# A change to a kernel

A Trainium2 kernel in raw Bass. Each change is traced through the code before it is run; then its result is given, and at the end why.

## The inputs

From the reference program:

~~~python
kernel_name = 'mk_xattn_ffn_d1_seqx_r4_9c85bd'
~~~

The reference program's inputs, by name, type and shape:

~~~text
x: float32 [8, 512, 256]
ctx_1024: float32 [8, 512, 256]
L0_xattn_Wq: float32 [256, 256]
L0_xattn_Wkv: float32 [256, 512]
L0_xattn_Wo: float32 [256, 256]
L0_xattn_rel_bias: float32 [32, 16]
L0_ffn_gate_weight: float32 [32, 256]
L0_ffn_e_score_correction_bias: float32 [32]
L0_ffn_experts_gate_up: float32 [32, 256, 256]
L0_ffn_experts_down: float32 [32, 256, 128]
L0_ffn_shared_gate_w: float32 [256, 256]
L0_ffn_shared_up_w: float32 [256, 256]
L0_ffn_shared_down_w: float32 [256, 256]
~~~

## The kernel

This version passes the check below. Parts that the changes do not touch are left out, as marked.

~~~python
import numpy as np
import concourse.bass as bass
import concourse.mybir as mybir
from contextlib import ExitStack
F32 = mybir.dt.float32
BF16 = mybir.dt.bfloat16
I32 = mybir.dt.int32
U32 = mybir.dt.uint32
ALU = mybir.AluOpType
ACT = mybir.ActivationFunctionType
X = mybir.AxisListType.X
P = 128
B, S, E = 8, 512, 256
H, D = 16, 16
TB = S // P
# ... lines 16 to 27 stand in the diff
ROW_FAR = KQ + 3
# ... lines 29 to 34 stand in the diff
FI, SI = 128, 256
REG = B * S + P
PADS = NE * REG
ROWW = E + 2 * NE
TILES = 224
NY = TOPK * B * S
SENT = -1e30
class Count:
    def __init__(self, sem, per=1, ahead=2):
        self.sem, self.per, self.ahead = sem, per, ahead
    def value(self, n, part=None):
        return (n + self.ahead) * self.per + (self.per if part is None else part)
def stand_alone(eng, passed):
    eng.sem_inc(passed, 1)
def build(nc, a, out):
    ctx = ExitStack()
    counts = []
    def sem(name):
        return ctx.enter_context(nc.semaphore(name))
    def count(name, per=1, ahead=2):
        c = Count(sem(name), per, ahead)
        counts.append(c)
        return c
    def dram(name, shape, dt):
        return nc.dram_tensor(name, shape, dt, kind="Internal").ap()
    with ctx:
# ... lines 61 to 67 stand in the diff
            x1=dram("x1", [B, P, TB, E], F32),
            slots=dram("slots", [PADS + P, ROWW], F32),
            tiletab=dram("tiletab", [3, P, 2], I32),
            y=dram("y", [NY, E], F32),
        )
        passed = sem("passed")
        c1, c2 = project_counts(count, sem), attend_counts(count, sem)
        c3, c4, c5 = route_counts(count, sem), expert_counts(count, sem), combine_counts(count, sem)
        with ExitStack() as held:
            ident = held.enter_context(nc.sbuf_tensor("ident", [P, P], F32))
            identb = held.enter_context(nc.sbuf_tensor("identb", [P, P], BF16))
# ... lines 79 to 91 stand in the diff
    def __init__(self, es, nc, a, sc, sem, ident, identb, banks, small, diagonals, rest, parts):
        def sb(name, shape, dt=F32):
            return es.enter_context(nc.sbuf_tensor("tb_" + name, shape, dt))
        self.a, self.sc, self.ident, self.identb = a, sc, ident, identb
        self.loaded, self.dve, self.pe, self.act, self.out = (sem("tb_" + n) for n in ("loaded", "dve", "pe", "act", "out"))
# ... lines 97 to 104 stand in the diff
        for dst, src in ((self.ident, "eye"), (self.rel, "rel_bias"), (self.oh_diag, "onehot_diag"), (self.oh_far, "onehot_far"),
                         (self.krows32, "krows")):
            sp.dma_start(dst[:, :], self.a[src]).then_inc(self.loaded, 16)
# ... lines 108 to 115 stand in the diff
                         self.fparts[:, p, :].rearrange("h (k s) -> h k s", k=TB)).then_inc(self.out, 16)
        sp.dma_start(sc["krows"], self.krows16[:, :]).then_inc(self.out, 16)
    def less_max(self, v):
        dve = self.dve
        v.wait_ge(self.loaded, 80)
        v.tensor_copy(self.identb[:, :], self.ident[:, :]).then_inc(dve, 1)
        v.reduce_max(self.relmax[:, :], self.rel[:, :], X).then_inc(dve, 1)
        v.wait_ge(dve, 2)
# ... lines 124 to 136 stand in the diff
        v.wait_ge(dve, FAR_READ)
        v.tensor_copy(fparts[:, 1, :], frest[:, 0, :]).then_inc(dve, 1)
        v.wait_ge(dve, FAR_READ + 1)
        v.tensor_sub(frest[:, 1, :], frest[:, 0, :], fparts[:, 1, :]).then_inc(dve, 1)
        v.wait_ge(dve, FAR_READ + 2)
        v.tensor_copy(fparts[:, 2, :], frest[:, 1, :]).then_inc(dve, 1)
        v.tensor_copy(self.krows16[:, :], self.krows32[:, :]).then_inc(dve, 1)
    def exp_diagonals(self, s):
        s.wait_ge(self.pe, 2)
        s.activation(self.ediag[:, :], self.pd, ACT.Exp).then_inc(self.act, 1)
    def products(self, t):
        t.wait_ge(self.dve, 3)
        t.transpose(self.pt, self.frest[:, 0, 0:BUCKETS], self.ident[0:H, 0:H]).then_inc(self.pe, 1)
        t.wait_ge(self.dve, 4)
        t.matmul(self.pd, self.relT[:, :], self.oh_diag[:, :], start=True, stop=True).then_inc(self.pe, 1)
# ... lines 152 to 158 stand in the diff
        weights=sem("pr_weights"), near_in=sem("pr_near_in"), half=sem("pr_half"),
        x_in=[count(f"pr_x_in{u}", 16) for u in range(2)], c_in=[count(f"pr_c_in{u}", 16) for u in range(2)],
        parts_out=[count(f"pr_parts_out{u}", 16) for u in range(2)], v_out=[count(f"pr_v_out{u}", 16) for u in range(2)],
        stats=count("pr_stats", 8), rstd=count("pr_rstd", 2), xn=count("pr_xn", TB),
        tp=count("pr_tp", 2), xnT=count("pr_xnT", 2), mm=count("pr_mm", 4), part1=count("pr_part1", 4),
# ... lines 164 to 170 stand in the diff
        wq = es.enter_context(nc.sbuf_tensor("wq", [P, EC, E], F32))
        wkv = es.enter_context(nc.sbuf_tensor("wkv", [P, EC, 2 * E], F32))
        half = es.enter_context(nc.sbuf_tensor("half", [P, TB], F32))
        x, xn, xnT, cT = pair("x", [P, TB, E]), pair("xn", [P, TB, E]), pair("xnT", [P, EC, S]), pair("cT", [P, EC, S])
        st, mv, var, rstd = pair("st", [P, TB, 6]), pair("mv", [P, TB, 2]), pair("var", [P, TB]), pair("rstd", [P, TB])
        parts, vt, rest = pair("parts", [P, 4, 3, S], BF16), pair("vt", [P, H // 4, TB, 4 * D]), pair("rest", [P, S])
# ... lines 177 to 183 stand in the diff
        parts_d = sc["parts"].rearrange("b k (m p) t s -> b p (k m) (t s)", p=P)
        @block.sync
        def _(sp):
            def load_x(n, u):
                sp.dma_start(x[u][:, :, :], x_rows[bass.ds(n, 1)].rearrange("o p t e -> (o p) t e")).then_inc(c["x_in"][u].sem, 16)
            def load_c(n, u):
                sp.dma_start(cT[u][:, :, :], cT_cols[bass.ds(n, 1)].rearrange("o p c s -> (o p) c s")).then_inc(c["c_in"][u].sem, 16)
            def step(n, u, last):
# ... lines 192 to 195 left out
                sp.dma_start(parts_d[bass.ds(n, 1)].rearrange("o p w s -> (o p) w s"),
                             parts[u][:, :, :, :].rearrange("p w t s -> p w (t s)")).then_inc(c["parts_out"][u].sem, 16)
                sp.wait_ge(c["v"].sem, c["v"].value(n))
                sp.dma_start(sc["v"][bass.ds(n, 1)].rearrange("o p g k w -> (o p) g k w"), vt[u][:, :, :, :]).then_inc(c["v_out"][u].sem, 16)
                if not last:
                    load_c(n + 2, u)
            for k in counts:
                if k.ahead:
                    sp.sem_inc(k.sem, k.ahead * k.per)
            tables.load(sp)
            load_x(0, 0)
            sp.dma_start(wq[:, :, :], a["wq"].rearrange("(c p) e -> p c e", p=P)).then_inc(c["weights"], 16)
            sp.dma_start(wkv[:, :, :], a["wkv"].rearrange("(c p) e -> p c e", p=P)).then_inc(c["weights"], 16)
            load_c(0, 0)
            load_x(1, 1)
            load_c(1, 1)
            tables.store(sp)
# ... lines 213 to 220 stand in the diff
            step(B - 1, 1, True)
# ... lines 222 to 228 stand in the diff
        @block.gpsimd
        def _(g):
            g.memset(half[:, :], -0.5).then_inc(c["half"], 1)
            g.wait_ge(c["half"], 1)
            def body(n, u):
                g.wait_ge(c["stats"].sem, c["stats"].value(n))
                stand_alone(g, passed)
# ... lines 236 to 242 left out
        def _(v):
            def stats(n, u, it):
# ... lines 245 to 247 left out
                for t in range(TB):
                    v.bn_stats(st[u][:, t, :], x[u][:, t, :]).then_inc(c["stats"].sem, 1)
                v.wait_ge(c["stats"].sem, c["stats"].value(n, TB))
                stand_alone(v, passed)
                for t in range(TB):
                    v.bn_aggr(mv[u][:, t, :], st[u][:, t, :]).then_inc(c["stats"].sem, 1)
            def normalise(n, u):
                v.wait_ge(c["rstd"].sem, c["rstd"].value(n))
                v.wait_ge(c["tp"].sem, c["tp"].value(n - 2))
# ... lines 257 to 259 left out
            def split(n, u, it, last):
                v.wait_ge(c["parts_out"][u].sem, c["parts_out"][u].value(it - 1))
                for w in range(4 + 1):
                    if w < 4:
                        v.wait_ge(c["part1"].sem, c["part1"].value(n, w + 1))
                        v.wait_ge(c["part3"].sem, c["part3"].value(n, w - 1))
                        v.tensor_sub(rest[w % 2][:, :], qk[w][:, :], parts[u][:, w, 0, :]).then_inc(c["rest"].sem, 1)
                    if w >= 1:
                        v.wait_ge(c["part2"].sem, c["part2"].value(n, w))
                        v.tensor_sub(parts[u][:, w - 1, 2, :], rest[(w - 1) % 2][:, :], parts[u][:, w - 1, 1, :]).then_inc(c["part3"].sem, 1)
                    if w == 2 and not last:
# ... lines 271 to 276 stand in the diff
                if not last:
                    stats(n + 1, 1 - u, it + u)
                split(n, u, it, last)
            with v.Fori(0, B // 2 - 1) as it:
                for u in range(2):
# ... lines 282 to 285 left out
        def _(s):
            def xnT_out(n, u):
                for i in range(EC):
                    s.wait_ge(c["tp"].sem, c["tp"].value(n, i + 1))
                    s.wait_ge(c["mm"].sem, c["mm"].value(n - 2, 2))
                    s.copy(xnT[u][:, i, :], tp[i][:, :]).then_inc(c["xnT"].sem, 1)
            def body(n, u, it, last):
                s.wait_ge(c["parts_out"][u].sem, c["parts_out"][u].value(it - 1))
                for w in range(4 + 1):
                    if w < 4:
                        s.wait_ge(c["mm"].sem, c["mm"].value(n, w + 1))
                        s.copy(parts[u][:, w, 0, :], qk[w][:, :]).then_inc(c["part1"].sem, 1)
                    if w >= 1:
                        s.wait_ge(c["rest"].sem, c["rest"].value(n, w))
                        s.copy(parts[u][:, w - 1, 1, :], rest[(w - 1) % 2][:, :]).then_inc(c["part2"].sem, 1)
                s.wait_ge(c["v_out"][u].sem, c["v_out"][u].value(it - 1))
                for i in range(2):
                    s.wait_ge(c["vmm"].sem, c["vmm"].value(n, i + 1))
                    s.copy(vt[u][:, :, 2 * i:2 * i + 2, :],
                           vp[i][:, :, :].rearrange("p k (g w) -> p g k w", w=4 * D)).then_inc(c["v"].sem, 1)
                if not last:
                    xnT_out(n + 1, 1 - u)
            tables.exp_diagonals(s)
# ... lines 309 to 315 left out
        def _(t_):
            def transposes(n, u):
                for i in range(EC):
                    t_.wait_ge(c["xn"].sem, c["xn"].value(n))
                    t_.wait_ge(c["xnT"].sem, c["xnT"].value(n - 1, i + 1))
                    for t in range(TB):
                        last = t_.transpose(tp[i][:, t * P:(t + 1) * P], xn[u][:, t, i * P:(i + 1) * P], ident[:, :])
                    last.then_inc(c["tp"].sem, 1)
            def body(n, u, it, last):
                for w in range(4):
# ... lines 326 to 330 left out
                    t_.wait_ge(c["rest"].sem, c["rest"].value(n - 1, w + 1))
                    for i in range(EC):
                        lhsT = wq[:, i, m * P:(m + 1) * P] if w < 2 else wkv[:, i, m * P:(m + 1) * P]
                        rhs = xnT[u][:, i, :] if w < 2 else cT[u][:, i, :]
                        mm = t_.matmul(qk[w][:, :], lhsT, rhs, start=(i == 0), stop=(i == EC - 1))
                    mm.then_inc(c["mm"].sem, 1)
                for k2 in range(2):
                    t_.wait_ge(c["v"].sem, c["v"].value(n - 1, k2 + 1))
                    for k in range(2):
                        kb = 2 * k2 + k
                        for i in range(EC):
                            mm = t_.matmul(vp[k2][:, k, :], cT[u][:, i, kb * P:(kb + 1) * P], wkv[:, i, E:2 * E],
                                           start=(i == 0), stop=(i == EC - 1))
                    mm.then_inc(c["vmm"].sem, 1)
# ... lines 345 to 352 stand in the diff
                for u in range(2):
                    body(it * 2 + u, u, it, False)
            body(B - 2, 0, B // 2 - 1, False)
            body(B - 1, 1, B // 2 - 1, True)
def attend_counts(count, sem):
    return dict(
        once=sem("at_once"), rows=sem("at_rows"),
        stack=[count(f"at_stack{i}", 16 * 2 * len(TERMS)) for i in range(2)], res=count("at_res", 16), x1_out=count("at_x1_out", 16),
# ... lines 361 to 367 stand in the diff
NH2 = NS // 2
CATCH_UP = 4
def score_tiles(k, first):
    if not first:
        return [(1, 2 * k), (1, 2 * k + 1)]
    if k < CATCH_UP:
        return [(0, NS - 4 * (CATCH_UP - k) + i) for i in range(4)]
    if k < CH // 2:
        return [(1, j) for j in range(*(NH2 * (k + i - CATCH_UP) // (CH // 2 - CATCH_UP) for i in range(2)))]
    return [(1, 2 * k), (1, 2 * k + 1)]
AT_MAX, AT_MAX_BACK = CH // 2 - 1, CH // 2 + 2
def second_half_at(first):
    return (CATCH_UP, CATCH_UP + 1, CATCH_UP + 2) if first else (0, 2, 3)
# ... lines 381 to 386 left out
RT_FIRST = CH - RT_SCATTER
TAIL_O, TAIL_ON, TAIL_COUNT, TAIL_WO, TAIL_STATS, TAIL_XN, TAIL_XT, TAIL_LG = 1, (3, 4), 5, (6, 7), 8, 10, (11, 12), 13
TAIL_CHOOSE_ON, TAIL_CHOOSE, TAIL_CHOOSE_STEPS, TAIL_COUNT_LAST = {0: 4, 1: 3, 2: 2, 3: 2}, range(14, 18), 4, 18
def load_stacks(sp, sc, qs, ks, loaded, n, odd, half):
    heads = slice(H // 2 * half, H // 2 * (half + 1))
    for i, (qi, ki) in enumerate(TERMS):
        for k, dst, part in ((0, qs, qi), (1, ks, ki)):
            src = sc["parts"][bass.ds(n, 1), k, heads.start * D:heads.stop * D, part, :].rearrange("o (h d) s -> (o d) h s", d=D)
            sp.dma_start(dst[i * D:(i + 1) * D, odd, heads, :], src).then_inc(loaded[half].sem, 16)
def near_range(kb):
    lo, hi = kb * P + NEAR_LO, kb * P + NEAR_LO + NEAR_W
    return max(lo, 0), min(hi, S), max(lo, 0) - lo
def route_counts(count, sem):
    return dict(
        once=sem("rt_once"), init=sem("rt_init"), end=sem("rt_end"), pads=sem("rt_pads"), padrow=sem("rt_padrow"),
        tab=sem("rt_tab"), tiles=sem("rt_tiles"), dummy=sem("rt_dummy"), base_out=count("rt_base_out", 16),
        scat=[count(f"rt_scat{u}", 16 * TB * TOPK, 0) for u in range(2)],
        shift=count("rt_shift"), stats=count("rt_stats", 8), rstd=count("rt_rstd", 2), xn=count("rt_xn", TB), tp=count("rt_tp", 2),
        xT=count("rt_xT", 2), lg=count("rt_lg"), ex=count("rt_ex", 2), r=count("rt_r", R_STEPS),
        cnt=count("rt_cnt"), up=count("rt_up", 2), silu=count("rt_silu", 2), h=count("rt_h", 4),
        dn=count("rt_dn", 2), base=count("rt_base", 2),
    )
R_SELECTED = 23
R_CHOSEN = 27
# ... lines 411 to 417 stand in the diff
        def rt(name, shape, dt=F32):
            return es.enter_context(nc.sbuf_tensor("rt_" + name, shape, dt))
        def pair(name, shape, dt=F32):
            return [rt(f"{name}{u}", shape, dt) for u in range(2)]
        def ps(name, shape, dt=F32):
            return es.enter_context(nc.psum_tensor("at_" + name, shape, dt))
        wo = sb("wo", [P, EC, E])
# ... lines 425 to 433 stand in the diff
        gate, wsh, wsd = rt("gate", [P, EC, NE]), rt("wsh", [P, EC, 2 * SI]), rt("wsd", [P, SI // P, E])
        ebias, regions = rt("ebias", [P, NE]), rt("regions", [P, NE])
        before, ones = rt("before", [P, P], BF16), rt("ones", [P, P], BF16)
        before32, half = rt("before32", [P, P]), rt("half", [P, TB])
        rows, slots = pair("rows", [P, TB, ROWW]), pair("slots", [P, TB, TOPK], U32)
        pairs = [b[:, :, E:ROWW].rearrange("p t (e c) -> p t e c", c=2) for b in rows]
        rows_i = [b[:, :, :, 1].bitcast(I32) for b in pairs]
        xT = [acc[:, n, :, :].rearrange("p t (c q) -> p c t q", c=EC) for n in range(B)]
        nmean = rt("nmean", [P, TB])
        st, mv, var, rstd = rt("st", [P, TB, 6]), rt("mv", [P, TB, 2]), rt("var", [P, TB]), rt("rstd", [P, TB])
        ex, sig, sfc = rt("ex", [P, TB, NE]), rt("sig", [P, TB, NE]), rt("sfc", [P, TB, NE])
# ... lines 445 to 454 left out
        index, ind, ind2 = rt("index", [P, 2]), rt("ind", [P, 2, NE]), rt("ind2", [P, 2, NE])
        ring = rt("ring", [P, YR])
        num, start, tab_i = rt("num", [P, 2]), rt("start", [P, 2]), rt("tab_i", [P, 3, 2], I32)
        sp_ = [ps(f"s{i}", [P, S]) for i in range(3)]
        st_ = [ps(f"st{i}", [P, S]) for i in range(3)]
        op = ps("o", [P, S])
# ... lines 461 to 465 left out
        up, down = [(st_[0], st_[1]), (st_[2], sp_[0])], [b[:, :].rearrange("p (t e) -> p t e", e=E) for b in sp_[1:3]]
        block = es.enter_context(nc.Block())
# ... lines 468 to 472 left out
        def pad(eng, experts):
            with eng.Fori(experts.start // 4, experts.stop // 4) as e4:
                for e in range(4):
                    at = eng.value_load(padidx[0:1, bass.ds(e4 * 4 + e, 1)], min_val=0, max_val=PADS - P)
                    eng.dma_start(sc["slots"][bass.ds(at, P), :], padrow[:, :]).then_inc(r["pads"], 16)
        @block.sync
        def _(sp):
            def maxima(n, i):
# ... lines 481 to 484 left out
                sp.dma_start(qs[ROW_MAX:ROW_FAR, n % 2, H // 2 * i:H // 2 * (i + 1), :].rearrange("t h s -> t (h s)"),
# ... lines 486 to 497 left out
            load_stacks(sp, sc, qs, ks, c["stack"], 0, 0, 1)
            maxima(0, 0)
            load_stacks(sp, sc, qs, ks, c["stack"], 1, 1, 0)
            for dst_, src in ((gate, a["gateT"].rearrange("(c p) e -> p c e", p=P)), (wsh, a["shared"]), (wsd, a["shared_dn"]),
                              (ebias, a["ebias"].to_broadcast([P, NE])),
                              (regions, a["regions"]), (before32, a["before"])):
                sp.dma_start(dst_[tuple(slice(None) for _ in dst_.shape)], src).then_inc(r["once"], 16)
            for n in range(B):
# ... lines 506 to 509 left out
                if n + 1 < B:
                    sp.wait_ge(c["st"].sem, c["st"].value(n - 1))
                    load_stacks(sp, sc, qs, ks, c["stack"], n + 1, (n + 1) % 2, 1)
# ... lines 513 to 515 left out
                if n + 2 < B:
                    sp.wait_ge(c["st"].sem, c["st"].value(n, CH))
                    load_stacks(sp, sc, qs, ks, c["stack"], n + 2, n % 2, 0)
                if n + 1 < B:
                    maxima(n + 1, 0)
            sp.wait_ge(c["st"].sem, c["st"].value(B - 1))
            sp.wait_ge(c["mul"].sem, c["mul"].value(B - 1))
            for i in range(B):
                part = slice(i * (NE // B * WE), (i + 1) * (NE // B * WE))
                if i == B - 2:
                    sp.wait_ge(c["onp"].sem, c["onp"].value(B - 1))
                sp.dma_start(weights[:, part], a["experts"][:, part]).then_inc(weights_in, 16)
# ... lines 528 to 534 left out
            sp.dma_start(tiles[:, :, :], sc["tiletab"].rearrange("w p c -> (w p c)").rearrange("(o w i) -> o w i", o=1, w=3)).then_inc(r["tiles"], 16)
            pad(sp, range(NE // 2, NE))
            sp.wait_ge(c["x1_out"].sem, c["x1_out"].value(B - 1))
            sp.wait_ge(r["tiles"], 16)
# ... lines 539 to 541 left out
        def _(v):
# ... lines 543 to 560 left out
            def divide(n, g):
                v.wait_ge(c["op"].sem, c["op"].value(n, g + 1))
                heads = mp[:, :, :].rearrange("p t (h w) -> p t h w", w=VW)
                v.wait_ge(c["on"].sem, c["on"].value(n, g))
# ... lines 565 to 567 left out
                v.tensor_tensor(on[:, :, 4 * g * D:4 * (g + 1) * D].rearrange("p t (h d) -> p t h d", d=D), heads[:, :, :, 0:D],
                                rc[:, :, :].rearrange("p t (h o) -> p t h o", o=1).to_broadcast([P, TB, 4, D]), ALU.mult).then_inc(c["on"].sem, 1)
            def add_residual(n, i):
# ... lines 571 to 574 left out
                v.tensor_add(half_, mp[:, :, :].rearrange("p a b -> p (a b)").rearrange("p (t e) -> p t e", e=E), half_).then_inc(c["x1"].sem, 1)
            def stats(b, tiles_):
# ... lines 577 to 579 left out
                for t in tiles_:
                    v.bn_stats(st[:, t, :], x1[b % 2][:, t, :]).then_inc(r["stats"].sem, 1)
            def aggregate(b):
                v.wait_ge(r["stats"].sem, r["stats"].value(b, TB))
                stand_alone(v, passed)
                for t in range(TB):
                    v.bn_aggr(mv[:, t, :], st[:, t, :]).then_inc(r["stats"].sem, 1)
# ... lines 587 to 597 left out
            def choose(b):
# ... lines 599 to 609 left out
                v.wait_ge(r["ex"].sem, r["ex"].value(b))
# ... lines 611 to 659 left out
            def tables():
# ... lines 661 to 696 left out
            def batch(n):
                first, last = n == 0, n == B - 1
# ... lines 699 to 766 left out
        def _(s):
            def exp(n, k):
                s.wait_ge(c["pv"].sem, c["pv"].value(n, (k - 4) // 2 + 1))
                for j in range(2):
                    m = 2 * k + j
                    s.wait_ge(c["st"].sem, c["st"].value(n, m + 1))
                    s.activation(pr[k % 4][:, j, :], st_[m % 3][:, :], ACT.Exp).then_inc(c["ex"].sem, 1)
            def o_out(n, g):
                s.wait_ge(c["pv"].sem, c["pv"].value(n, 4 * g + 4))
                s.wait_ge(c["op"].sem, c["op"].value(n, g - 1))
                s.copy(o_sb[g % 2][:, :], op[:, :]).then_inc(c["o"].sem, 1)
# ... lines 778 to 789 left out
            def normalise(b, t):
# ... lines 791 to 794 left out
                s.activation(rows[b % 2][:, t, 0:E], x1[b % 2][:, t, :], ACT.Identity, bias=nmean[:, t:t + 1],
                             scale=rstd[:, t:t + 1]).then_inc(r["xn"].sem, 1)
            def xT_out(b, i):
                s.wait_ge(r["tp"].sem, r["tp"].value(b, i + 1))
                s.copy(xT[b][:, i, :, :], mp[:, :, :]).then_inc(r["xT"].sem, 1)
            def logits_exp(b):
                s.wait_ge(r["lg"].sem, r["lg"].value(b))
                s.wait_ge(r["r"].sem, r["r"].value(b - 1, 1))
                s.activation(ex[:, :, :], m_lg, ACT.Exp, scale=-1.0).then_inc(r["ex"].sem, 1)
                s.wait_ge(r["ex"].sem, r["ex"].value(b, 1))
                s.add(ex[:, :, :], ex[:, :, :], 1.0).then_inc(r["ex"].sem, 1)
# ... lines 806 to 809 left out
            def shared_out(b, i):
                s.wait_ge(r["dn"].sem, r["dn"].value(b, i + 1))
                s.copy(acc[:, b, 2 * i:2 * i + 2, :], down[i]).then_inc(r["base"].sem, 1)
            def batch(n):
                first, last = n == 0, n == B - 1
                for k in range(CH):
                    if not first:
# ... lines 817 to 819 left out
                        if k - 1 in (AT_ON0, AT_ON1):
                            onT_out(n - 1, (AT_ON0, AT_ON1).index(k - 1))
                        if RT_XN < k <= RT_XN + TB:
                            normalise(n - 1, k - 1 - RT_XN)
                        if k - 1 in RT_XT:
                            xT_out(n - 1, RT_XT.index(k - 1))
                        if k - 1 == RT_LG:
                            logits_exp(n - 1)
                    if k in (10, 18, 26):
                        o_out(n, (10, 18, 26).index(k))
                        if not last:
                            v_out(n + 1, (10, 18, 26).index(k))
                    if k == second_half_at(first)[2]:
# ... lines 833 to 836 left out
            def tail():
                o_out(B - 1, 3)
                for k in range(len(pieces)):
                    if k in TAIL_ON:
                        onT_out(B - 1, TAIL_ON.index(k))
# ... lines 842 to 844 left out
                    if k in TAIL_XT:
                        xT_out(B - 1, TAIL_XT.index(k))
# ... lines 847 to 857 left out
            for n in range(B):
                batch(n)
            tail()
        @block.gpsimd
        def _(g_):
# ... lines 863 to 869 stand in the diff
            def norm(b):
                g_.wait_ge(r["stats"].sem, r["stats"].value(b))
                stand_alone(g_, passed)
                g_.tensor_scalar(var[:, :], mv[:, :, 1], EPS, None, ALU.add).then_inc(r["rstd"].sem, 1)
                g_.wait_ge(r["rstd"].sem, r["rstd"].value(b, 1))
                g_.tensor_tensor(rstd[:, :], var[:, :], half[:, :], ALU.pow).then_inc(r["rstd"].sem, 1)
            def scatter(b, i):
                t, j = i // TOPK, i % TOPK
                if i == 0:
                    g_.wait_ge(r["r"].sem, r["r"].value(b))
                    stand_alone(g_, passed)
                g_.indirect_dma_start(sc["slots"], bass.IndirectOffsetOnAxis(ap=slots[b % 2][:, t, j:j + 1], axis=0),
# ... lines 882 to 893 left out
            g_.memset(wgt[:, :, NE:NE + 1], 1e-20).then_inc(init, 1)
            g_.iota(first_row[:, 0:1], [[0, 1]], base=-1, channel_multiplier=TB * TOPK, allow_small_or_imprecise_dtypes=True).then_inc(init, 1)
            g_.iota(index[:, :], [[1, 2]], base=0, channel_multiplier=2, allow_small_or_imprecise_dtypes=True).then_inc(init, 1)
            g_.iota(ring[:, :], [[-1, YR]], base=YR - 1, channel_multiplier=0, allow_small_or_imprecise_dtypes=True).then_inc(init, 1)
            g_.wait_ge(init, 11)
# ... lines 899 to 905 stand in the diff
                        scatter(n - 3, RT_FIRST + k)
                    if n >= 2 and k >= RT_SCATTER:
                        scatter(n - 2, k - RT_SCATTER)
            for i in range(RT_FIRST, TB * TOPK):
# ... lines 910 to 919 left out
        def _(t):
            def scores(n, j):
                h_, qb = j // TB, j % TB
# ... lines 923 to 927 left out
                t.matmul(sp_[j % 3][:, :], qs[0:KQ, n % 2, h_, qb * P:(qb + 1) * P], ks[0:KQ, n % 2, h_, :], start=True, stop=True).then_inc(c["s"].sem, 1)
            def chunk(n, k, between):
                g, kb, two = k // 8, k // 2 % TB, k % 2
                if k in (0, CH // 2):
                    nm_in = c["nm_in"][k // (CH // 2)]
                    t.wait_ge(nm_in.sem, nm_in.value(n))
                for j in range(2):
                    h_ = 4 * g + 2 * two + j
                    if j:
                        between()
# ... lines 938 to 948 stand in the diff
                for hh in range(4):
                    k = 2 * i + hh // 2
                    last = t.matmul(op[32 * hh:32 * hh + VW, :], vt[:, kb, 4 * g + hh, :], pr[k % 4][:, hh % 2, :],
                                    start=(kb == 0), stop=(kb == TB - 1))
                last.then_inc(c["pv"].sem, 1)
            def o_back(n, g, misc_free):
                t.wait_ge(c["o"].sem, c["o"].value(n, g + 1))
                misc_free()
                for q in range(TB):
                    last = t.transpose(mp[:, q, :], o_sb[g % 2][:, q * P:(q + 1) * P], ident[:, :])
                last.then_inc(c["op"].sem, 1)
            def on_back(n, i):
                if i == 0:
                    t.wait_ge(c["on"].sem, c["on"].value(n))
                else:
                    t.wait_ge(c["onT"].sem, c["onT"].value(n, 1))
                for q in range(TB):
                    last = t.transpose(mp[:, q, :], on[:, q, i * P:(i + 1) * P], ident[:, :])
                last.then_inc(c["onp"].sem, 1)
            def project_out(n, i):
# ... lines 969 to 973 left out
                for q in range(2):
                    for i2 in range(EC):
                        last = t.matmul(out[:, q * E:(q + 1) * E], onT[:, i2, (2 * i + q) * P:(2 * i + q + 1) * P], wo[:, i2, :],
                                        start=(i2 == 0), stop=(i2 == EC - 1))
                last.then_inc(c["wo"].sem, 1)
            def maxima_back(n, i, misc_free):
                t.wait_ge(c["nm"].sem, c["nm"].value(n, 5 * (i + 1)))
                misc_free()
                stand_alone(t, passed)
                for p in range(3):
                    last = t.transpose(mpb[0:NH2, p * P:(p + 1) * P], nmb[:, p, NH2 * i:NH2 * (i + 1)], identb[:, :])
                last.then_inc(c["nmp"].sem, 1)
            def rows_back(b, i, misc_free):
# ... lines 987 to 991 left out
                for q in range(TB):
                    last = t.transpose(mp[:, q, :], rows[b % 2][:, q, i * P:(i + 1) * P], ident[:, :])
                last.then_inc(r["tp"].sem, 1)
# ... lines 995 to 1000 left out
            def count(b, misc_free):
                t.wait_ge(r["r"].sem, r["r"].value(b, R_SELECTED))
                misc_free()
                t.matmul(m_sel, identb[:, :], selb[:, 0:TB, :], start=True, stop=True)
                t.matmul(m_cnt, before[:, :], selb[:, :, :], start=True, stop=False)
                for q in range(TB):
                    last = t.matmul(m_cnt[:, q + 1:TB + 1, :], ones[:, :], selb[:, q:q + 1, :].to_broadcast([P, TB - q, NE]),
                                    start=False, stop=(q == TB - 1))
                last.then_inc(r["cnt"].sem, 1)
            def shared_up(b, i):
                t.wait_ge(r["h"].sem, r["h"].value(b - 1, 2 * i + 2))
                for bank, col in zip(up[i], (i * P, SI + i * P)):
# ... lines 1013 to 1023 left out
            def batch(n):
                first, last = n == 0, n == B - 1
                def counted():
                    t.wait_ge(r["r"].sem, r["r"].value(n - 2, R_COUNTED))
                for k in range(CH):
                    todo = [] if last else score_tiles(k, first)
# ... lines 1030 to 1035 left out
                    if k == 1 and not first:
                        values(n - 1, CH // 2 - 1)
# ... lines 1038 to 1041 left out
                    if k == second_half_at(first)[1]:
                        maxima_back(n, 1, lambda: t.wait_ge(c["nmT"].sem, c["nmT"].value(n, 1)) if first else
                                    t.wait_ge(c["on"].sem, c["on"].value(n - 1, 3)))
                    if not first:
                        if k == AT_O_LAST:
                            o_back(n - 1, 3, lambda: (t.wait_ge(c["nmT"].sem, c["nmT"].value(n)),
                                                      t.wait_ge(c["on"].sem, c["on"].value(n - 1, 3))))
                        if k in (AT_ON0, AT_ON1):
                            on_back(n - 1, (AT_ON0, AT_ON1).index(k))
                        if k in (AT_WO0, AT_WO1):
                            project_out(n - 1, (AT_WO0, AT_WO1).index(k))
                        if k in RT_XT:
                            rows_back(n - 1, RT_XT.index(k), lambda: t.wait_ge(c["on"].sem, c["on"].value(n, 2)))
                        if k == RT_LG:
                            logits(n - 1)
                    if n >= 2 and k == RT_COUNT:
                        count(n - 2, lambda: t.wait_ge(c["on"].sem, c["on"].value(n, 1)))
                    if k == AT_MAX_BACK and not last:
                        maxima_back(n + 1, 0, counted if n >= 2 else lambda: t.wait_ge(c["on"].sem, c["on"].value(n, 1)))
                    if k in AT_O:
                        g = AT_O.index(k)
                        def read():
# ... lines 1064 to 1071 left out
                            elif first:
                                t.wait_ge(c["on"].sem, c["on"].value(n, g))
                            else:
                                t.wait_ge(r["ex"].sem, r["ex"].value(n - 1))
                        o_back(n, g, read)
            def tail():
                values(B - 1, CH // 2 - 1)
                t.wait_ge(c["ex"].sem, c["ex"].value(B - 1))
                t.wait_ge(c["mx"].sem, c["mx"].value(B - 1))
                for k in range(len(pieces)):
                    if k == TAIL_O:
                        o_back(B - 1, 3, lambda: t.wait_ge(c["on"].sem, c["on"].value(B - 1, 3)))
                    if k in TAIL_ON:
                        on_back(B - 1, TAIL_ON.index(k))
                    if k == TAIL_COUNT:
                        count(B - 2, lambda: t.wait_ge(c["onT"].sem, c["onT"].value(B - 1)))
# ... lines 1088 to 1091 left out
                    if k in TAIL_XT:
                        rows_back(B - 1, TAIL_XT.index(k), lambda: t.wait_ge(c["x1"].sem, c["x1"].value(B - 1)))
                    if k == TAIL_LG:
                        logits(B - 1)
                    if k == TAIL_COUNT_LAST:
                        count(B - 1, lambda: t.wait_ge(r["ex"].sem, r["ex"].value(B - 1)))
# ... lines 1098 to 1113 left out
XR = 16
YR = 8
WE = (EC * 2 * FI) + E
def expert_counts(count, sem):
    def each(name, per=1, ahead=2, ring=2):
        return [count(f"ex_{name}{u}", per, ahead) for u in range(ring)]
    return dict(
        weights=sem("ex_weights"), x1_in=sem("ex_x1_in"), sums=sem("ex_sums"), x_in=each("x_in", 16, ring=XR), y_out=each("y_out", 16, 0, YR),
        tp=each("tp"), xT=each("xT"), up=each("up"), silu=each("silu"), h=each("h"),
# ... lines 1123 to 1128 left out
def load_results(sp, sc, c, y, n):
    for k, tiles in zip(c["y_in"][n % CR], (slice(0, TB // 2), slice(TB // 2, TB))):
        sp.dma_start(y[n % CR][:, tiles, :, :].rearrange("p t j e -> p t (j e)"), result_rows(sc)[n, :, tiles]).then_inc(k.sem, 16)
def experts(nc, a, sc, c, c5, passed, ident, tiles, weights, acc, ready):
    with ExitStack() as es:
        def ring(k, name, shape, dt=F32):
            return [es.enter_context(nc.sbuf_tensor(f"ex_{name}{u}", shape, dt)) for u in range(k)]
        def banks(name):
            return [es.enter_context(nc.psum_tensor(f"ex_{name}{u}", [P, 512], F32)) for u in range(2)]
# ... lines 1138 to 1141 left out
        tp, up, hp, dp = banks("tp"), banks("up"), banks("hp"), banks("dp")
# ... lines 1143 to 1167 left out
        def _(sp):
            def load(n, u):
                sp.dma_start(x[u][:, :], sc["slots"][bass.ds(entry(sp, 0, n, PADS), P), :]).then_inc(c["x_in"][u].sem, 16)
# ... lines 1171 to 1196 left out
        def _(s):
# ... lines 1198 to 1202 left out
            def xT_out(v, at):
                s.wait_ge(step("tp", v).sem, at("tp", v))
# ... lines 1205 to 1217 left out
        def _(v):
            def weigh(w, at, used):
# ... lines 1220 to 1223 left out
                v.tensor_scalar(y[w % YR][:, :], dp[w % 2][:, 0:E], wi[w % U][:, 0:1], None, ALU.mult).then_inc(step("y", w).sem, 1)
            def choice(n, u, at, used):
# ... lines 1226 to 1229 left out
                v.tensor_copy(wi[u][:, :], x[u][:, bass.ds(column + E, 2)]).then_inc(step("wi", u).sem, 1)
            def body(u, it, at, first, last):
# ... lines 1232 to 1237 left out
                if last:
                    part = slice(u % 2 * TB // 2, (u % 2 + 1) * TB // 2)
                    v.wait_ge(c["x1_in"], 16 * B)
                    v.tensor_tensor(acc[:, u // 2, part, :], acc[:, u // 2, part, :], x1[:, u // 2, part, :], ALU.add).then_inc(c["sums"], 1)
# ... lines 1242 to 1245 left out
        def _(t):
            def x_back(v, at):
# ... lines 1248 to 1250 left out
                last.then_inc(step("tp", v).sem, 1)
# ... lines 1252 to 1260 left out
            def h_back(v, at):
                t.wait_ge(step("h", v).sem, at("h", v))
                t.transpose(hp[v % 2][:, 0:P], h[v % 2][:, :], ident[:, :]).then_inc(step("ht", v).sem, 1)
# ... lines 1264 to 1280 left out
            t.wait_ge(c["weights"], 16 * B)
# ... lines 1282 to 1289 left out
def combine_counts(count, sem):
    return dict(y_in=[[count(f"co_y_in{u}{i}", 16) for i in range(2)] for u in range(CR)], out=sem("co_out"),
                add=count("co_add", ADDS), rest=count("co_rest", 2))
ADDS = CV + 2
def combine(nc, a, sc, c, passed, ident, acc, weights, out):
    U = CR
    with ExitStack() as es:
        y = result_buffers(weights)
        rest = [[es.enter_context(nc.psum_tensor(f"co_rest{u}{i}", [P, 2 * E], F32)) for i in range(2)] for u in range(2)]
# ... lines 1299 to 1307 left out
        def _(s):
            for n in range(B):
                s.wait_ge(c["add"].sem, c["add"].value(n))
                s.dma_start(out_rows[n], acc[:, n, :, :]).then_inc(c["out"], 16)
            s.wait_ge(c["out"], 16 * B)
        @block.vector
        def _(v):
            for n in range(B):
                for k in c["y_in"][n % U]:
                    v.wait_ge(k.sem, k.value(n // U))
                for j in range(CV):
                    if j:
                        v.wait_ge(c["add"].sem, c["add"].value(n, j))
                    v.tensor_tensor(acc[:, n, :, :], acc[:, n, :, :], y[n % U][:, :, j, :], ALU.add).then_inc(c["add"].sem, 1)
                v.wait_ge(c["add"].sem, c["add"].value(n, CV))
                for half in range(2):
                    at = slice(half * TB // 2, (half + 1) * TB // 2)
                    v.wait_ge(c["rest"].sem, c["rest"].value(n, half + 1))
                    v.tensor_tensor(acc[:, n, at, :], acc[:, n, at, :], rest[n % 2][half][:, :].rearrange("p (t e) -> p t e", e=E), ALU.add).then_inc(c["add"].sem, 1)
        @block.tensor
        def _(t):
            for n in range(B):
# ... lines 1330 to 1333 left out
                for half in range(2):
                    for j in range(CV, TOPK):
                        mm = t.matmul(rest[n % 2][half][:, :], ident[:, :], y[n % U][:, 2 * half:2 * half + 2, j, :], start=(j == CV), stop=(j == TOPK - 1))
                    mm.then_inc(c["rest"].sem, 1)
# ... lines 1338 to 1349 left out
        before=np.triu(np.ones((P, P), np.float32), 1),
# ... lines 1351 to 1378 left out
~~~

## The check

Each version is built for the chip and then run in the instruction-level simulator with its race detector on. The run must end, and the outputs must be finite and agree with the reference within bounds. A version can fail by a data race, a semaphore race, a deadlock, NaN or inf, wrong values, a read of memory that it has not written, or a refusal by the build. The simulator fills memory that was never written with NaN and refuses most reads of bytes that still belong to an earlier tile.

## Change 1, to the kernel above

~~~diff
--- before.py
+++ after.py
@@ -16,12 +16,20 @@
 EC = E // P
 NT = B * TB
 EPS = 1e-5
+PE_PAIRS = (1, 7)
+POOL_PAIRS = tuple(i for i in range(H // 2) if i not in PE_PAIRS)
+HP, HB = 2 * len(POOL_PAIRS), 2 * len(PE_PAIRS)
+def runs(pairs_):
+    first = [i for i in pairs_ if i - 1 not in pairs_]
+    last = [i for i in pairs_ if i + 1 not in pairs_]
+    return [(2 * pairs_.index(i), 2 * i, 2 * (j - i + 1)) for i, j in zip(first, last)]
 BUCKETS = 32
 BUCKET_STARTS = [0, 1, 2, 3, 4, 5, 6, 7, 8, 12, 16, 23, 32, 46, 64, 91]
 FAR = BUCKET_STARTS[-1]
 NEAR_LO = -(FAR - 1)
 NEAR_W = P + 2 * (FAR - 1)
 DIAG = NEAR_W + P - 1
+TABLES = HP * NEAR_W + 3 * HB * NEAR_W // 2
 TERMS = [(0, 0), (0, 1), (1, 0), (1, 1), (0, 2), (2, 0)]
 KQ = len(TERMS) * D
 ROW_MAX = KQ
@@ -29,6 +37,7 @@
 KS = ROW_FAR + 3 * TB
 VW = 32
 CH = 2 * TB * 4
+ON_POOL = [2 * (k // 8) + k % 2 in POOL_PAIRS for k in range(CH)]
 NS = H * TB
 NE, TOPK, NG, TOPG, SCALE = 32, 6, 8, 4, 2.5
 GS = NE // NG
@@ -61,7 +70,7 @@
         sc = dict(
             parts=dram("parts", [B, 2, E, 3, S], BF16),
             v=dram("v", [B, P, H // 4, TB, 4 * D], F32),
-            diag=dram("diag", [H, P, DIAG + P], F32),
+            diag=dram("diag", [HP, P, DIAG + P], F32), diagb=dram("diagb", [3, HB, P, DIAG + P], BF16),
             krows=dram("krows", [KS - ROW_MAX, S], BF16),
             far=dram("far", [3, TB, H, S], BF16),
             negmax=dram("negmax", [B, 3, NS, P], BF16),
@@ -79,13 +88,14 @@
             tiles = held.enter_context(nc.sbuf_tensor("tiles", [1, 3, 2 * P], I32))
             ready = held.enter_context(nc.sbuf_tensor("ready", [P, YR], I32))
             weights = held.enter_context(nc.sbuf_tensor("weights", [P, NE * WE], F32))
-            near = weights[:, 0:H * NEAR_W].rearrange("p (h w) -> p h w", h=H)
-            qs, ks = (weights[:, H * NEAR_W + i * H * S:H * NEAR_W + (i + 1) * H * S].bitcast(BF16)
+            near = weights[:, 0:HP * NEAR_W].rearrange("p (h w) -> p h w", h=HP)
+            nearb = weights[:, HP * NEAR_W:TABLES].bitcast(BF16).rearrange("p (t h w) -> p t h w", t=3, h=HB)
+            qs, ks = (weights[:, TABLES + i * H * S:TABLES + (i + 1) * H * S].bitcast(BF16)
                       .rearrange("p (u h s) -> p u h s", u=2, h=H) for i in range(2))
-            spare = weights[:, H * NEAR_W + 2 * H * S:NE * WE]
-            project(nc, a, sc, counts, sem, c1, c2, passed, ident, identb, near, qs, ks)
+            spare = weights[:, TABLES + 2 * H * S:NE * WE]
+            project(nc, a, sc, counts, sem, c1, c2, passed, ident, identb, near, nearb, weights[:, 0:2 * TB * S], qs, ks)
             with nc.sbuf_tensor("acc", [P, B, TB, E], F32) as acc:
-                attend(nc, a, sc, c2, c3, passed, ident, identb, near, qs, ks, tiles, weights, c4["weights"], spare, acc, ready)
+                attend(nc, a, sc, c2, c3, passed, ident, identb, near, nearb, qs, ks, tiles, weights, c4["weights"], spare, acc, ready)
                 experts(nc, a, sc, c4, c5, passed, ident, tiles, weights, acc, ready)
                 combine(nc, a, sc, c5, passed, ident, acc, weights, out)
 class Tables:
@@ -97,8 +107,9 @@
         self.rel, self.relmax, self.relT = sb("rel", [H, BUCKETS]), sb("relmax", [H, 1]), sb("relT", [BUCKETS, H])
         self.oh_diag, self.oh_far = sb("oh_diag", [BUCKETS, DIAG]), sb("oh_far", [BUCKETS, TB * S])
         self.ediag, self.krows32 = sb("ediag", [H, DIAG]), sb("krows32", [KS - ROW_MAX, S])
+        self.dparts, self.drest = sb("dparts", [H, 3, DIAG], BF16), sb("drest", [H, DIAG])
         self.krows16 = sb("krows16", [KS - ROW_MAX, S], BF16)
-        self.frest = rest[0:H].rearrange("p h w -> p (h w)")[:, 0:2 * TB * S].rearrange("p (i s) -> p i s", i=2)
+        self.frest = rest[0:H].rearrange("p (i s) -> p i s", i=2)
         self.fparts = parts[0:H].rearrange("p h s -> p (h s)")[:, 0:3 * TB * S].rearrange("p (i s) -> p i s", i=3)
         self.pt, self.pd, self.pf = small[0:BUCKETS, 0:H], diagonals[0:H, 0:DIAG], [b[0:H, :] for b in banks]
     def load(self, sp):
@@ -108,8 +119,15 @@
     def store(self, sp):
         sc = self.sc
         sp.wait_ge(self.act, 1)
-        skewed = bass.AP(tensor=sc["diag"].tensor, offset=0, ap=[[P * (DIAG + P), H], [DIAG + P + 1, P], [1, DIAG]])
-        sp.dma_start(skewed, self.ediag[:, :].rearrange("h (o i) -> h o i", o=1).to_broadcast([H, P, DIAG])).then_inc(self.out, 16)
+        def skew(name, at, src, width):
+            dst = bass.AP(tensor=sc[name].tensor, offset=at * P * (DIAG + P), ap=[[P * (DIAG + P), width], [DIAG + P + 1, P], [1, DIAG]])
+            sp.dma_start(dst, src.rearrange("h (o i) -> h o i", o=1).to_broadcast([width, P, DIAG])).then_inc(self.out, 16)
+        for at, h, width in runs(POOL_PAIRS):
+            skew("diag", at, self.ediag[h:h + width, :], width)
+        sp.wait_ge(self.dve, DIAG_SPLIT)
+        for p in range(3):
+            for at, h, width in runs(PE_PAIRS):
+                skew("diagb", p * HB + at, self.dparts[h:h + width, p, :], width)
         sp.wait_ge(self.dve, FAR_SPLIT)
         for p in range(3):
             sp.dma_start(sc["far"][p].rearrange("k h s -> h k s"),
@@ -124,13 +142,25 @@
         v.tensor_scalar(self.frest[:, 0, 0:BUCKETS], self.rel[:, :], self.relmax[:, 0:1], None, ALU.subtract).then_inc(dve, 1)
         v.wait_ge(self.pe, 1)
         v.tensor_copy(self.relT[:, :], self.pt).then_inc(dve, 1)
+    def split_diagonals(self, v):
+        dve, dparts, drest = self.dve, self.dparts, self.drest
+        v.wait_ge(self.pe, 2)
+        v.tensor_copy(dparts[:, 0, :], self.pd).then_inc(dve, 1)
+        v.wait_ge(dve, 5)
+        v.tensor_sub(drest[:, :], self.pd, dparts[:, 0, :]).then_inc(dve, 1)
+        v.wait_ge(dve, 6)
+        v.tensor_copy(dparts[:, 1, :], drest[:, :]).then_inc(dve, 1)
+        v.wait_ge(dve, 7)
+        v.tensor_sub(drest[:, :], drest[:, :], dparts[:, 1, :]).then_inc(dve, 1)
+        v.wait_ge(dve, 8)
+        v.tensor_copy(dparts[:, 2, :], drest[:, :]).then_inc(dve, 1)
     def split_far(self, v):
         dve, fparts, frest = self.dve, self.fparts, self.frest
         v.wait_ge(self.pe, 3)
         for k in range(TB):
             at = slice(k * S, (k + 1) * S)
             v.tensor_copy(fparts[:, 0, at], self.pf[k]).then_inc(dve, 1)
-        v.wait_ge(dve, 4 + TB)
+        v.wait_ge(dve, DIAG_SPLIT + TB)
         for k in range(TB):
             at = slice(k * S, (k + 1) * S)
             v.tensor_sub(frest[:, 0, at], self.pf[k], fparts[:, 0, at]).then_inc(dve, 1)
@@ -152,7 +182,8 @@
         for k in range(TB):
             last = t.matmul(self.pf[k], self.relT[:, :], self.oh_far[:, k * S:(k + 1) * S], start=True, stop=True)
         last.then_inc(self.pe, 1)
-FAR_READ = 4 + 2 * TB
+DIAG_SPLIT = 9
+FAR_READ = DIAG_SPLIT + 2 * TB
 FAR_SPLIT = FAR_READ + 4
 def project_counts(count, sem):
     return dict(
@@ -164,7 +195,7 @@
         rest=count("pr_rest", 4), part2=count("pr_part2", 4), part3=count("pr_part3", 4),
         vmm=count("pr_vmm", 2), v=count("pr_v", 2),
     )
-def project(nc, a, sc, counts, sem, c, c2, passed, ident, identb, near, qs, ks):
+def project(nc, a, sc, counts, sem, c, c2, passed, ident, identb, near, nearb, scratch, qs, ks):
     def pair(name, shape, dt=F32):
         return [es.enter_context(nc.sbuf_tensor(f"pr_{name}{u}", shape, dt)) for u in range(2)]
     with ExitStack() as es:
@@ -177,7 +208,7 @@
         tp = [es.enter_context(nc.psum_tensor(f"pr_tp{i}", [P, S], F32)) for i in range(EC)]
         qk = [es.enter_context(nc.psum_tensor(f"pr_qk{i}", [P, S], F32)) for i in range(4)]
         vp = [es.enter_context(nc.psum_tensor(f"pr_vp{i}", [P, 2, E], F32)) for i in range(2)]
-        tables = Tables(es, nc, a, sc, sem, ident, identb, qk, tp[1], tp[0], near, ks[:, 1, :, :])
+        tables = Tables(es, nc, a, sc, sem, ident, identb, qk, tp[1], vp[0][:, :, :].rearrange("p k e -> p (k e)"), scratch, ks[:, 1, :, :])
         block = es.enter_context(nc.Block())
         x_rows = a["x"].rearrange("(b t p) e -> b p t e", b=B, t=TB)
         cT_cols = a["ctxT"].rearrange("(c p) (b s) -> b p c s", p=P, b=B)
@@ -213,8 +244,10 @@
             with sp.Fori(0, B // 2 - 1) as it:
                 for u in range(2):
                     step(it * 2 + u, u, False)
-            sp.wait_ge(tables.out, 80)
+            sp.wait_ge(tables.out, 16 * (len(runs(POOL_PAIRS)) + 3 * len(runs(PE_PAIRS)) + 4))
             sp.dma_start(near[:, :, :], sc["diag"][:, :, P - 1:P - 1 + NEAR_W].rearrange("h k j -> k h j")).then_inc(c["near_in"], 16)
+            for p in range(3):
+                sp.dma_start(nearb[:, p, :, :], sc["diagb"][p, :, :, P - 1:P - 1 + NEAR_W].rearrange("h k j -> k h j")).then_inc(c["near_in"], 16)
             step(B - 2, 0, True)
             sp.wait_ge(c["parts_out"][0].sem, c["parts_out"][0].value(0))
             load_stacks(sp, sc, qs, ks, c2["stack"], 0, 0, 0)
@@ -222,7 +255,7 @@
             for u in range(2):
                 sp.dma_start(ks[ROW_MAX:KS, u, :, :], sc["krows"].rearrange("r (o s) -> r o s", o=1).to_broadcast([KS - ROW_MAX, H, S])).then_inc(c2["rows"], 16)
                 sp.dma_start(qs[ROW_FAR:KS, u, :, :], sc["far"].rearrange("p k h s -> (p k) h s")).then_inc(c2["rows"], 16)
-            sp.wait_ge(c["near_in"], 16)
+            sp.wait_ge(c["near_in"], 64)
             for u in range(2):
                 sp.wait_ge(c["parts_out"][u].sem, c["parts_out"][u].value(B // 2 - 1))
                 sp.wait_ge(c["v_out"][u].sem, c["v_out"][u].value(B // 2 - 1))
@@ -271,6 +304,7 @@
                         normalise(n + 1, 1 - u)
             tables.less_max(v)
             stats(0, 0, 0)
+            tables.split_diagonals(v)
             normalise(0, 0)
             tables.split_far(v)
             def body(n, u, it, last):
@@ -345,8 +379,8 @@
                 if not last:
                     transposes(n + 1, 1 - u)
             tables.products(t_)
+            transposes(0, 0)
             t_.wait_ge(tables.act, 1)
-            transposes(0, 0)
             t_.wait_ge(tables.dve, FAR_READ)
             t_.wait_ge(c["weights"], 32)
             with t_.Fori(0, B // 2 - 1) as it:
@@ -361,7 +395,7 @@
         nm_out=[count(f"at_nm_out{i}", 16) for i in range(2)], nm_in=[count(f"at_nm_in{i}", 16) for i in range(2)],
         v_in=count("at_v_in", 16), v=count("at_v", H // 4), v_ones=sem("at_v_ones"),
         s=count("at_s", NS), mx=count("at_mx", NS, 3), nm=count("at_nm", 10), nmp=count("at_nmp", 2), nmT=count("at_nmT", 2),
-        st=count("at_st", 2 * CH), ex=count("at_ex", 2 * CH), mul=count("at_mul", CH), pv=count("at_pv", CH // 2),
+        st=count("at_st", 2 * CH), ex=count("at_ex", 2 * CH), mul=count("at_mul", sum(ON_POOL)), pv=count("at_pv", CH // 2),
         o=count("at_o", 4), op=count("at_op", 4), rc=count("at_rc", 4), on=count("at_on", 4),
         onp=count("at_onp", EC), onT=count("at_onT", EC), wo=count("at_wo", 2), x1=count("at_x1", 2),
     )
@@ -411,7 +445,7 @@
 R_COUNTED = 34
 R_STEPS = 39
 T_LAST = 19
-def attend(nc, a, sc, c, r, passed, ident, identb, near, qs, ks, tiles, weights, weights_in, spare, acc, ready):
+def attend(nc, a, sc, c, r, passed, ident, identb, near, nearb, qs, ks, tiles, weights, weights_in, spare, acc, ready):
     with ExitStack() as es:
         def sb(name, shape, dt=F32):
             return es.enter_context(nc.sbuf_tensor("at_" + name, shape, dt))
@@ -425,9 +459,9 @@
         vt = sb("vt", [P, TB, H, VW])
         vc = spare[:, 0:TB * E].rearrange("p (g k w) -> p g k w", g=H // 4, k=TB)
         pr = [sb(f"pr{i}", [P, 2, S]) for i in range(4)]
-        o_sb = [spare[:, TB * E + i * S:TB * E + (i + 1) * S] for i in range(2)]
+        o_sb = [sb(f"o_sb{i}", [P, S]) for i in range(2)]
         rc = sb("rc", [P, TB, 4])
-        on = spare[:, TB * E + 2 * S:2 * TB * E + 2 * S].rearrange("p (t e) -> p t e", e=E)
+        on = spare[:, TB * E:2 * TB * E].rearrange("p (t e) -> p t e", e=E)
         onT = sb("onT", [P, EC, S])
         x1 = [sb(f"x1_{u}", [P, TB, E]) for u in range(2)]
         nm, nmr, nmb, nmT = sb("nm", [P, NS]), sb("nmr", [P, 2, NS]), sb("nmb", [P, 3, NS], BF16), sb("nmT", [NH2, 2, 3, P], BF16)
@@ -863,7 +897,7 @@
             def near_bias(n, k):
                 g, kb, two = k // 8, k // 2 % TB, k % 2
                 lo, hi, at = near_range(kb)
-                h_ = 4 * g + 2 * two
+                h_ = 2 * POOL_PAIRS.index(2 * g + two)
                 g_.wait_ge(c["ex"].sem, c["ex"].value(n, 2 * k + 2))
                 g_.tensor_tensor(pr[k % 4][:, :, lo:hi], pr[k % 4][:, :, lo:hi], near[:, h_:h_ + 2, at:at + hi - lo],
                                  ALU.mult).then_inc(c["mul"].sem, 1)
@@ -899,7 +933,8 @@
             g_.memset(padrow[:, E:ROWW].rearrange("p (e c) -> p e c", c=2)[:, :, 1].bitcast(I32), 1 << 20).then_inc(r["padrow"], 1)
             for n in range(B):
                 for k in range(CH):
-                    near_bias(n, k)
+                    if ON_POOL[k]:
+                        near_bias(n, k)
                     if n >= 1 and k == RT_RSTD:
                         norm(n - 1)
                     if n >= 3 and k < TB * TOPK - RT_FIRST:
@@ -938,11 +973,20 @@
                     m = 2 * k + j
                     if m == 0 or m >= 3:
                         t.wait_ge(c["ex"].sem, c["ex"].value(n, max(m - 2, 0)))
-                    t.matmul(st_[m % 3][:, :], ks[0:KS, n % 2, h_, kb * P:(kb + 1) * P], qs[0:KS, n % 2, h_, :],
-                             start=True, stop=True).then_inc(c["st"].sem, 1)
+                    last = t.matmul(st_[m % 3][:, :], ks[0:KS, n % 2, h_, kb * P:(kb + 1) * P], qs[0:KS, n % 2, h_, :],
+                                    start=True, stop=ON_POOL[k])
+                    if not ON_POOL[k]:
+                        lo, hi, at = near_range(kb)
+                        for p in range(3):
+                            last = t.matmul(st_[m % 3][:, lo:hi], identb[:, :], nearb[:, p, 2 * PE_PAIRS.index(2 * g + two) + j, at:at + hi - lo],
+                                            start=False, stop=(p == 2))
+                    last.then_inc(c["st"].sem, 1)
             def values(n, i):
                 g, kb = i // TB, i % TB
-                t.wait_ge(c["mul"].sem, c["mul"].value(n, 2 * i + 2))
+                if ON_POOL[2 * i] or ON_POOL[2 * i + 1]:
+                    t.wait_ge(c["mul"].sem, c["mul"].value(n, sum(ON_POOL[0:2 * i + 2])))
+                if not ON_POOL[2 * i] or not ON_POOL[2 * i + 1]:
+                    t.wait_ge(c["ex"].sem, c["ex"].value(n, 4 * i + 4))
                 if kb == 0:
                     t.wait_ge(c["v"].sem, c["v"].value(n, g + 1))
                     t.wait_ge(c["o"].sem, c["o"].value(n, g))
~~~

### Trace

1. Hunks in order.
 - New constants: `PE_PAIRS`, `POOL_PAIRS`, `HP`, `HB`, `runs`, `TABLES`, `ON_POOL`.
 - DRAM: `diag` shrinks to HP heads, and `diagb` is added.
 - `weights`: split anew into `near`, `nearb`, `qs`, `ks`, `spare`. `frest` moves to `scratch`.
 - `Tables`: gains `dparts`, `drest`, `split_diagonals`. `store` becomes several skewed DMAs. Counts shift by 5 and now start from `DIAG_SPLIT`.
 - `pd` moves from `tp[0]` to `vp[0]`. The `out` wait becomes a formula and the `near_in` wait becomes 64.
 - `transposes(0, 0)` moves above the wait on `tables.act`.
 - `at_mul` changes its per-count. `o_sb` becomes its own pair of tensors and `on` moves down in `spare`.
 - `near_bias` runs only for pool pairs. `chunk` adds bias matmuls and `values` changes its waits.

2. Constants. POOL_PAIRS=(0,2,3,4,5,6), HP=12, HB=4, NEAR_W=308, DIAG=435. `runs(POOL_PAIRS)` gives (0,0,2),(2,4,10); `runs(PE_PAIRS)` gives (0,2,2),(2,14,2). Every table row 0..11 and 0..3 is written once. A `diagb` row starts at `p * HB + at`, up to 11, inside 3*4.

3. Do the narrow reads touch unwritten DRAM? The row pitch is 563. The skew puts element i of row k at column k+i, so columns k..k+434 are written. The read takes columns 127..434, which lie inside that range for k=0 and for k=127. The last write ends at 127*563+127+434, below 128*563. All bytes that are read exist.

4. Layout of `weights`. TABLES=12*308+3*4*308/2=3696+1848=5544 words. `nearb` holds 3696 bf16 = 3*4*308. `qs` is words 5544..13736, `ks` 13736..21928, and `spare` has 24576-21928=2648. `vc` plus `on` need 2048, so they fit. The old `o_sb` pair would have needed 1024 more.

5. `scratch` is words 0..4096 and overlaps `near` and the start of `nearb`. Can their loads overwrite live `frest`? The loads follow the `tables.out` wait, and `store` waits for `FAR_SPLIT` before its far DMAs. DVE counts: 4 from `less_max`, 5 from the diagonals (9), 4 copies (13), 4 subtractions (17=FAR_READ), then 4 more (21=FAR_SPLIT). The last `frest` read is inside that count. Inner waits 5, 6, 7, 8 name the preceding operation each time.

6. `tables.out`: 2 pool runs + 3*2 PE runs + 3 far + 1 krows = 12 DMAs = 192. The formula gives 16*(2+6+4)=192. `near_in` gets 1+3 DMAs = 64. Both are full totals, so no partial completion can satisfy them.

7. Reuse of PSUM in the projection. `transposes(0, 0)` writes `tp[0]`, no longer used by tables, and `tp[1]`, which held `pt`. The DVE copy of `pt` is dve increment 4, and `products` waits for 4 before the `pd` matmul on the same PE stream. `vp[0]` is first overwritten in `body`, after `tables.act` 1 and dve 17; both readers of `pd` are done. `pd` is 435 fp32, within one bank.

8. Does anything order ACT and DVE on `pd`? `exp_diagonals` waits for pe 2 and reads `vp[0]`. `split_diagonals` also waits for pe 2, then reads the same bank at dve steps 5 and 6. Nothing printed makes either wait for the other. The Trainium skill's PSUM page counts two engines reading one bank and quadrant at once as a collision. Only `stats(0, 0, 0)` stands before the DVE reads: four `bn_stats`, a wait, four `bn_aggr`, all after `x` arrives. That delay makes overlap unlikely in time but is not an order. Neither access writes, so it is not a conflict of data. Whether the detector counts read against read is not settled by the lines; it stays the open risk.

9. Does the early PE move deadlock? Transposes need `xn`, from `normalise(0, 0)`, which follows `split_diagonals`, which needs only pe 2 and its own increments. All three products precede the transposes. `normalise` also needs `rstd` from Pool, fed by `stats`. No cycle.

10. Bias matmuls. For kb=0: lo=0, hi=218, at=90. For kb=1: lo=38, hi=346, at=0. For kb=3: lo=294, hi=512, at=0, width 218. `identb` transposed times `nearb` puts table row m on key partition m, the layout `near_bias` uses. The head index is 2*index+j, agreeing with h_=2*(2g+two)+j. The first matmul has start=True over 512 columns, so its bits are set and the three later ones add. `stop` has no hardware effect by that page; `count` likewise closes over only part of its group. `st` rises once per m, on the last matmul.

11. Values: `pd` is rel minus relmax, at most 0, before the exp. Adding it before `ACT.Exp` equals multiplying by its exp after. Three bf16 parts keep about 24 bits. The unbiased maxima remain upper bounds, so there is no overflow.

12. Counts for `mul`: ON_POOL has 24 true entries of 32. For i=0, k=0 is pool and k=1 is PE: `mul` part 1 and `ex` part 4. For i=4 (g=1) both are pool: sum over 0..9 = 4+2=6. For i=15: part 24, and `ex` part 64, 2*CH. `exp` still waits on `pv` before it reuses `pr[k % 4]`, so dropping the Pool step leaves no write-after-read gap.

13. Final weight loads. Pieces are 3072 words. `near` and `nearb` lie in pieces 0 and 1; SP waits for `st` and `mul` of B-1 first, which cover both readers. `on` at 22952..23976 lies in piece 7, `ks` ends at 21928 in piece 7; the `onp` wait before piece 6 covers `on`. `o_sb` is outside, and `o_out` writes it whole before `o_back` reads.

14. Space. Projection: near 193 KB plus 2610+1740 bytes is about 197,600 of about 212,800. Attention: the printed tensors, with `o_sb` adding 4096, come to about 201,100 bytes. The tensors on the left-out lines decide the rest, so the total cannot be formed.

15. Operands: DVE subtractions have one PSUM input and aligned partitions; the PE takes bf16 with bf16; SP copies without a cast. All are legal.

16. Weighing: the riskiest new access is the bias matmuls' read of `nearb`, closed by the `near_in` wait for 64 and by the block boundary. The unordered pair of reads on `pd` and the unseen attention space are the residual doubts; neither is a certain failure. The forecast is a pass.

Verdict before the run: it passes the check (chance of passing: 70 in 100).

### Result

The version failed with a data race.

~~~text
PsumBankConflict: PSUM bank conflict (core 0): DVE READ(pr_vp0) and the earlier Activation READ(pr_vp0) both use PSUM bank 6, partitions 0-31, and nothing orders them: the earlier instruction is Activation instruction #1 and engine DVE is only synchronized with Activation instructions through #0.
Prior Instruction I-628 : ACT Activation wait:S[tb_pe]>=2 out=[dt.float32@tb_ediag_set:[[435, 16], [1, 435]]] in=[dt.float32@pr_vp0_set:[[512, 16], [1, 435]], 0, 1, 0] func=ActivationFunctionType.Exp  update:S[tb_act]++1
Current Instruction I-365 : DVE TensorCopy wait:S[tb_pe]>=2 out=[dt.bfloat16@tb_dparts_set:[[1305, 16], [1, 435]]] in=[dt.float32@pr_vp0_set:[[512, 16], [1, 435]]]  update:S[tb_dve]++1
~~~

## Trying a fix

Step 8 found this fault. The current `TensorCopy` on DVE and prior `Exp` on Activation, its #1, both wait only `S[tb_pe]>=2` and read `pr_vp0`, bank 6, partitions 0-31. DVE knows Activation through #0. `split_diagonals` must wait for `tb_act` 1, which covers both its reads of `pd`.

~~~diff
--- before.py
+++ after.py
@@ -146,4 +146,5 @@
         dve, dparts, drest = self.dve, self.dparts, self.drest
         v.wait_ge(self.pe, 2)
+        v.wait_ge(self.act, 1)
         v.tensor_copy(dparts[:, 0, :], self.pd).then_inc(dve, 1)
         v.wait_ge(dve, 5)
~~~

The exp is what raises `tb_act`, so both DVE reads of `pd` now follow it. The exp needs only pe 2, which rests on dve 3 and 4 from `less_max`, so no cycle forms. No count or allocation changes. What remains is risk the first failure may have hidden: attention space, a `mul` wait on a left-out line, or the bias matmuls' partly covered accumulation group. These look sound where printed, so a pass is likely. Chance of passing: 82 in 100.

The patched version passed the check.

The run bears out the order that step 8 found missing: both DVE reads of `pd` now follow the `Exp`, and the check passes; the patched version was not run on a chip. The patch cures the fault and keeps the whole change. The `wait_ge(self.pe, 2)` kept beside it adds nothing, since the activation waits for the same count. No other printed place needs mending.

## Why change 1 failed

The deciding rule stands in the Trainium skill's PSUM page: two different engines on one bank and 32-partition quadrant need an order, even when both only read. Before the change the activation was the only reader of `self.pd`, so the wait on the PE was enough. A run on a chip can go wrong if the reads overlap: the same page reports error 1004 and wrong data for a Scalar read with a Vector read. Whether `stats(0, 0, 0)` would keep them apart in time was not run.

The trace in hindsight. Step 8 found the exact pair, then let it go. It wrote "Neither access writes, so it is not a conflict of data" and that "Whether the detector counts read against read is not settled by the lines". Yet the PSUM page it cites includes reads against reads and says such readers mostly get wrong data, and nothing in the check's text exempts two reads; the result reports this bank conflict as a data race. The identical waits in `exp_diagonals` and `split_diagonals` decided the case before any run, for the delay from `stats(0, 0, 0)` is timing, not order. Step 16 then ranked the pair as a doubt, though the missing order does not depend on the schedule.

Step 14's attention total rests on lines left out, as the step itself admits. The build comes before the run, so the failed run already showed that the space suffices, and it was not a risk that the first failure could have hidden, as the try supposed. In step 2 a `diagb` write starts at row 10 at most, not 11; with its width of 2 it ends at row 11, still inside 3*4. The deciding counts in steps 5, 6 and 12 hold.

To carry over. When a change adds a second engine's read of a PSUM bank, look for an order between the two readers, for instance by a wait of one on the other or through a third engine; a shared wait on the producer does not order them, and on trn2 reads of one bank and quadrant by two engines at the same time collide.
